# A change to a kernel

A Trainium2 kernel in raw Bass. Each change is traced through the code before it is run; then its result is given, and at the end why.

## The inputs

From the reference program:

~~~python
kernel_name = 'mk_gps_d1_gnn_r8_b77f11'
~~~

The reference program's inputs, by name, type and shape:

~~~text
x: float32 [1250, 768]
src: int32 [41250]
dst: int32 [41250]
L0_gnn_W1: float32 [768, 2048]
L0_gnn_att_src1: float32 [4, 512]
L0_gnn_att_dst1: float32 [4, 512]
L0_gnn_b1: float32 [2048]
L0_gnn_W2: float32 [2048, 768]
L0_gnn_att_src2: float32 [1, 768]
L0_gnn_att_dst2: float32 [1, 768]
L0_gnn_b2: float32 [768]
L0_mix_qkv_w: float32 [2304, 768]
L0_mix_qkv_b: float32 [2304]
L0_mix_proj_w: float32 [768, 768]
L0_mix_proj_b: float32 [768]
L0_mix_rf: float32 [256, 96]
L0_ffn_Wg: float32 [768, 4]
L0_ffn_bg: float32 [4]
L0_ffn_Wge: float32 [4, 768, 8]
L0_ffn_bge: float32 [4, 8]
L0_ffn_W1: float32 [32, 768, 384]
L0_ffn_b1: float32 [32, 384]
L0_ffn_W2: float32 [32, 384, 768]
L0_ffn_b2: float32 [32, 768]
~~~

## The kernel

This version passes the check below. Parts that the changes do not touch are left out, as marked.

~~~python
from contextlib import ExitStack
import concourse.bass as bass
from concourse import mybir
F32 = mybir.dt.float32
F16 = mybir.dt.float16
BF16 = mybir.dt.bfloat16
I32 = mybir.dt.int32
ALU = mybir.AluOpType
ACT = mybir.ActivationFunctionType
AX = mybir.AxisListType
N = 1250
NT = 10
P = N // NT
D = 768
KD = D // 128
H1 = 4
C1 = 512
F1 = H1 * C1
KF = F1 // 128
# ... lines 20 to 24 left out
RB = 5
EROWS = 324
# ... lines 27 to 31 left out
SLO = 314
# ... lines 33 to 35 left out
MD = D // MH
# ... lines 37 to 39 left out
EPG = NE // NG
NB = 4
FM = 384
KM = FM // 128
SLOT = 128
MAXT = (4 * N + NE * (SLOT - 1)) // SLOT + NE // 4
AHEAD = 3
MAX_AT = 5
XR = 3
NTAB = MAXT + AHEAD + 1
SLOPE = 0.2
# ... lines 51 to 53 left out
    def __init__(self, eng, sem):
        self.eng, self.sem, self.base, self.i, self.per, self.j = eng, sem, 0, 0, 0, 0
# ... lines 56 to 67 left out
    def __init__(self, cx, wide, rest):
        square = lambda a: a.rearrange("p (t d) -> p t d", d=P)
        self.rows = [wide[:, 0:2 * N].rearrange("p (r n) -> p r n", n=N)]
        self.cnt = [square(wide[0:P, (2 + b) * N:(3 + b) * N]) for b in range(2)]
        self.u = square(wide[0:P, 4 * N:5 * N])
        self.e = [square(rest[0:P, b * N:(b + 1) * N]) for b in range(2)]
        self.wt = [square(rest[0:P, (2 + b) * N:(3 + b) * N]) for b in range(2)]
        self.e_ready, self.exp_done, self.w_ready = (cx.sem("gat1_" + s) for s in ("e_ready", "exp_done", "w_ready"))
        self.rows_loaded = [cx.sem(f"gat1_rows_loaded{b}") for b in range(2)]
        self.c_loaded = [cx.sem(f"gat1_c_loaded{b}") for b in range(2)]
class Ctx:
    def __init__(self, nc):
        self.nc, self.sems = nc, []
    def sem(self, name):
        self.sems.append(self.nc.alloc_semaphore(name=name))
        return self.sems[-1]
    def release(self, sems):
        self.nc.clear_and_free_semaphores(sems)
        self.sems = [s for s in self.sems if s not in sems]
    def clear(self):
        self.nc.clear_and_free_semaphores(self.sems)
        self.sems = []
        with self.nc.Block(no_gpsimd_drain=True):
# ... lines 91 to 94 left out
def sb(nc, st, name, shape, dt=F32):
    return st.enter_context(nc.sbuf_tensor(name, shape, dt))
def pb(nc, st, name, shape, dt=F32):
    return st.enter_context(nc.psum_tensor(name, shape, dt))
# ... lines 99 to 128 left out
    blank, loaded, iotas, key_ready, turned, span_ready, copied = (
        cx.sem("edge_" + s) for s in
        ("blank", "loaded", "iotas", "key_ready", "turned", "span_ready", "copied"))
    dve_step = cx.sem("norm_dve_step")
# ... lines 133 to 161 left out
        T = [pb(nc, st, f"edge_T{j}", [128, EROWS]) for j in range(2)]
        block = st.enter_context(nc.Block(no_gpsimd_drain=True))
# ... lines 164 to 315 left out
def proj_phase(nc, cx, block, bank, num, num_used, wa2_step, summed, projected, attn, w, w_loaded, proj_b, gnn_b2, x, xr, x_loaded, x1_dram, ident, W2, a_src2, a_dst2, wa2, stores):
    (loaded, turned, copied_a, copied_d, biased) = (
        cx.sem("proj_" + s) for s in ("loaded", "turned", "copied_a", "copied_d", "biased"))
    a2_loaded = cx.sem("proj_a2_loaded")
    SUMS = 2 * MH
    KC = 4
    w2_loaded = [cx.sem(f"proj_w2_loaded{c}") for c in range(KF // KC)]
# ... lines 323 to 426 left out
def load_mix_weights(sp, half, c, wqkvT, qkv_b, w, brow, w_loaded, b_loaded):
    HW = D // 2
# ... lines 429 to 431 left out
def mix_phase(nc, cx, st, block, bank, rfT, rf_loaded, xnT, ident, w, brow, w_loaded, b_loaded, attn, gnn_w1, a_src, a_dst,
              wa, keyT, sloT, span_tiles, counting, ct_dram, load_second, load_proj, num, num_used, s_stored):
    HH = MH // 2
    HW = HH * MD
    A, HT = MD + 1, NT // 2
# ... lines 437 to 442 left out
     phi, exped, kv_step, kv_copied, consts, kv_opened) = (
# ... lines 444 to 451 left out
    dve_step = cx.sem(tag + "dve_step")
    a_loaded, wa_step = cx.sem(tag + "a_loaded"), cx.sem(tag + "wa_step")
    KH = KD // 2
# ... lines 455 to 477 left out
    S = bank[5][:, 0:SLO]
# ... lines 479 to 483 left out
        second = eng.value_load(spans[0:1, win:win + 1], min_val=RB, max_val=EROWS - RB)
# ... lines 485 to 514 left out
        step = Chain(dve, dve_step)
# ... lines 516 to 647 left out
    def _(pe):
# ... lines 649 to 702 left out
        def open_sums(half):
# ... lines 704 to 706 left out
            for j in range(2):
                pe.matmul(KVf[j], zero[:], vs[:].rearrange("p h a -> p (h a)"), start=True, stop=False,
                          skip_group_check=True).then_inc(kv_opened, 1)
        def numerators(half):
            pe.wait_ge(s_evac, PER * NT * (half + 1))
            with pe.Fori(0, HH // 2) as i:
# ... lines 713 to 720 left out
                for b in range(2):
                    pe.wait_ge(q_exped, i * 12 + (FEATS * half + 6 * b + 12))
                    for j in range(2):
                        pe.wait_ge(num_used, i * 4 + (SUMS * half + 2 * b + j + 1))
                        for t in range(HT):
                            tt = j * HT + t
                            for m in range(2):
                                last = pe.matmul(R[j][:, t, :], phiq[b][:, m, tt * P:(tt + 1) * P],
                                                 kv[:, bass.ds(i * 2 + b, 1), m, :], start=(m == 0), stop=(m == 1),
                                                 skip_group_check=True)
                        last.then_inc(num, 1)
        with pe.register(tag + "count_turn_pe") as count:
            pe.reg_mov(count, 1)
            for half in range(2):
# ... lines 735 to 741 left out
                for t in range(NT):
# ... lines 743 to 754 left out
                    if more:
                        gemm(2, g + 1, t + 1, v_done, v_evac)
# ... lines 757 to 763 stand in the diff
    MASK0, MAX_PER, MAX_PAIR, MT_PAIR = 1, 3, 16, 17
    J = 2 * H1
    turn_pair = lambda t: MASK0 + 4 * t // MAX_PER
# ... lines 767 to 779 stand in the diff
    c_stores = [cx.sem(f"mask_cstored{b}") for b in range(2)]
    ones_set = cx.sem("first_ones_set")
    dve_step, al_kept = cx.sem("mask_step"), cx.sem("first_al_kept")
    with ExitStack() as st:
        wide, rest = space
        w = [rest[:, 0:KD * C1].rearrange("p (k n) -> p k n", n=C1), sb(nc, st, "gnn_w1_1", [128, KD, C1])[:]]
        S1, S2, S4 = (sb(nc, st, f"first_S{i}", [128, HK, TOK]) for i in (1, 2, 4))
        WT = [[rest[:, KD * C1 + i * HK * HC:KD * C1 + (i + 1) * HK * HC].rearrange("p (k n) -> p k n", n=HC)
               for i in range(3)],
              [sb(nc, st, f"first_W1{i}", [128, HK, HC])[:] for i in (1, 2, 4)]]
# ... lines 790 to 798 left out
        T = bank[0:3]
        X = [bank[j][0:P, :] for j in (3, 4)]
        Y2, Y5, Y4 = (bank[j][0:P, :] for j in (5, 6, 7))
        width = [4, 4, 2]
        tiles = lambda bank, j, rows: bank[rows, 0:width[j] * P].rearrange("p (t d) -> p t d", d=P)
        B = lambda hd, i, j: w[hd % 2][:, i * HK:(i + 1) * HK, j * HC:(j + 1) * HC]
# ... lines 805 to 867 left out
        def _(dve):
# ... lines 869 to 874 left out
            def weight_sum(hd, i):
# ... lines 876 to 886 left out
                else:
                    dve.wait_ge(t_ready, 4 * hd + 2)
                    ins = dve.tensor_tensor(W[2], B(hd, 1, 0), W[1], ALU.subtract)
# ... lines 890 to 903 left out
            def some_largest(n, part):
                first = MAX_PER * (n - MASK0)
# ... lines 906 to 930 left out
            def slopes():
                step(dve.scalar_tensor_tensor(gat.u, gat.u, SLOPE, gat.u, ALU.mult, ALU.max))
# ... lines 933 to 935 left out
            def weights(t):
                dve.wait_ge(gat.exp_done, t + 1)
                dve.wait_ge(gat.c_loaded[t], 32)
                dve.tensor_tensor(gat.wt[t], gat.e[t], gat.cnt[t], ALU.mult).then_inc(gat.w_ready, 1)
            for n in range(PAIRS):
                hd, i = n // HT, n % HT
                tile_of(n, c11, p2_done, 0, 0, Y2)
                some_largest(n, 0)
                if n == PAIRS - 1:
                    dve.wait_ge(gat.e_ready, 1)
# ... lines 946 to 952 stand in the diff
                if n == PAIRS - 2:
                    for b in range(2):
                        dve.wait_ge(mask_stores[b], 16 * (NT // 2))
                    dve.wait_ge(al_kept, 1)
# ... lines 957 to 964 stand in the diff
                if i >= 1 and hd + 1 < H1:
                    weight_sum(hd + 1, i - 1)
                if n == MAX_PAIR - 1:
                    dve.wait_ge(maxed, H1 * NT)
# ... lines 969 to 977 left out
        def _(act):
            def keep(n, i, j, use):
# ... lines 980 to 1019 left out
        def _(pe):
            def product(bank, stationary, moving, fresh, done):
                for k in range(HK):
                    last = pe.matmul(bank[:, 0:HC], stationary(k), moving[:, k, :], start=fresh and k == 0,
                                     stop=k == HK - 1, skip_group_check=True)
                last.then_inc(done, 1)
            def first(n):
                hd, t = n // HT, n % HT
                if t == 0:
                    pe.wait_ge(w_loaded[hd % 2], 16 * (hd // 2 + 1))
                if n >= 2:
                    pe.wait_ge(x_kept, 3 * (n - 1))
                product(X[n % 2], lambda k: xnT[:, k, t * P:(t + 1) * P], B(hd, 0, 0), True, x_done)
# ... lines 1033 to 1091 left out
            for n in range(PAIRS):
# ... lines 1093 to 1104 left out
                if n == MAX_PAIR:
                    pe.wait_ge(copied, NT)
                    pe.wait_ge(m_ready, 1)
                    for j in range(3):
# ... lines 1109 to 1120 stand in the diff
    HT16 = 16 * NT // 2
    with ExitStack() as st:
        brow = sb(nc, st, "gat1_brow", [128, F1])
        rows = [gat.rows[0], sb(nc, st, "gat1_rows1", [128, 2, N])[:]]
        rden = [sb(nc, st, f"gat1_rden{b}", [P, 1]) for b in range(2)]
# ... lines 1126 to 1139 stand in the diff
                             ).then_inc(rows_loaded[b], 16)
                sp.dma_start(rows[b][:, 1, :], mT_dram[bass.ds(hd, 1), :].partition_broadcast(128)
                             ).then_inc(rows_loaded[b], 16)
            def body(hd, b, first, last):
# ... lines 1144 to 1147 left out
                for t in range(2 if first else 0, NT):
                    sp.wait_ge(w_ready, hd * NT + (t - 1))
                    rows_dma(sp, cnt[t % 2], c_dram[t, :, :].rearrange("p (t d) -> p t d", d=P), c_loaded[t % 2])
                    if first and t % 2 == 0:
                        load_second_weights(sp, t // 2 - 1, W2, w2, w2_loaded)
                    if last and t in (6, 7):
                        sp.wait_ge(stored[t - 6], (H1 - 1) * HT16 + 16)
                        sp.dma_start(first_pair[:, t - 6, :], h1T_dram[t - 6, :, :]).then_inc(first_loaded, 16)
# ... lines 1156 to 1170 stand in the diff
                    dve.wait_ge(rows_loaded[hb], (hd - hb) * 16 + 32)
                dve.wait_ge(e_ready, g)
                step(dve.tensor_tensor(u, al[:, :, bass.ds(hd, 1)].to_broadcast([P, NT, P]),
                                       rows[hb][0:P, 0:1, t * P:(t + 1) * P].to_broadcast([P, NT, P]), ALU.add))
                step(dve.scalar_tensor_tensor(u, u, SLOPE, u, ALU.mult, ALU.max))
                dve.wait_ge(w_ready, g - 1)
                dve.tensor_tensor(e[b], u, rows[hb][0:P, 1:2, t * P:(t + 1) * P].to_broadcast([P, NT, P]),
                                  ALU.subtract).then_inc(e_ready, 1)
            def weights(hd, t):
                b, g = t % 2, hd * NT + t
                dve.wait_ge(exp_done, g + 1)
                dve.wait_ge(c_loaded[b], hd * (2 * HT16) + 32 * (t // 2 + 1))
                dve.wait_ge(agg, g + 1)
                dve.tensor_tensor(wt[b], e[b], cnt[b], ALU.mult).then_inc(w_ready, 1)
            def normalise(hd, t):
# ... lines 1186 to 1194 stand in the diff
                if not (isinstance(g, int) and g == 0):
                    dve.wait_ge(elu_ready, g)
                dve.tensor_scalar(mn[b][:], o[b][:], 0.0, None, ALU.min).then_inc(mn_ready, 1)
            def elu(hd, t):
                b, g = t % 2, hd * NT + t
                dve.wait_ge(exp_mn, g + 1)
                dve.scalar_tensor_tensor(o[b][:], mn[b][:], -1.0, o[b][:], ALU.add, ALU.max).then_inc(elu_ready, 1)
            def body(hd, hb, first, last):
                for t in range(NT):
                    if t + 2 < NT:
                        scores(hd, t + 2, hb)
                    elif not last:
# ... lines 1207 to 1212 stand in the diff
                    elif not last:
                        weights(hd + 1, t + 2 - NT)
# ... lines 1215 to 1217 left out
        def _(act):
# ... lines 1219 to 1223 left out
            def body(hd, hb, first, last):
                for t in range(NT):
# ... lines 1226 to 1230 left out
                    act.wait_ge(mn_ready, hd * NT + (t + 3))
                    act.activation(mn[b][:], mn[b][:], ACT.Exp).then_inc(exp_mn, 1)
# ... lines 1233 to 1239 stand in the diff
            heads(body)
        @block.tensor
# ... lines 1242 to 1254 stand in the diff
            def turn(hd, t):
                b, g = t % 2, hd * NT + t
                pe.wait_ge(elu_ready, g + 1)
                pe.wait_ge(t_evac, g + 1)
# ... lines 1259 to 1264 stand in the diff
                    if t + 1 < NT:
# ... lines 1266 to 1271 stand in the diff
    KC, HW = 4, D // 2
    for j in range(2):
# ... lines 1274 to 1280 stand in the diff
    W = HW + 2
# ... lines 1282 to 1293 stand in the diff
        cx.sem("gat2m_" + s) for s in
        ("row_loaded", "mask_loaded", "maxed", "m_ready", "m_turned", "m_copied", "m_stored"))
    dve_step = cx.sem("gat2m_step")
    with ExitStack() as st:
        junk = sb(nc, st, "gat2p_junk", [P, N])
        alT, mT = junk[0:2, :], junk[0:1, :]
# ... lines 1300 to 1321 stand in the diff
                for i in range(2):
                    sp.wait_ge(h1_stored[i], 16 * ((H1 - 1) * HT + n + 1))
                    sp.dma_start(pair[n % 2][:, i, :], h1T_dram[2 * n + i, :, :]).then_inc(in_loaded[n % 2], 16)
            def load_mask(t):
                rows_dma(sp, mask[:, t, :], mask_dram[t, :, :], mask_loaded)
            def load_sums(n):
# ... lines 1328 to 1333 stand in the diff
                sp.wait_ge(s4_kept, 16 * (n - 1))
                load_pair(n)
                for t in range(4 * (n - 2), min(4 * (n - 1), NT)):
                    load_mask(t)
            sp.wait_ge(x_done, 3 * (HT - 1))
            sp.wait_ge(s4_kept, 16 * (HT - 1))
# ... lines 1340 to 1351 left out
            sp.wait_ge(maxed, NT)
            rows_dma(sp, cnt0, c_dram[0, :, :].rearrange("p (t d) -> p t d", d=P), c_loaded)
        @block.gpsimd
        def _(pool):
            for n in range(HT):
                pool.wait_ge(s1_ready, n + 1)
                pool.dma_start(s_dram[n, :, 0:PART], S).then_inc(s1_kept, 16)
                pool.wait_ge(s4_ready, n + 1)
                pool.dma_start(s_dram[n, :, PART:2 * PART], A(n, 0, 1)).then_inc(s4_kept, 16)
        @block.vector
        def _(dve):
            step = Chain(dve, dve_step)
            def row_sums(n):
                dve.wait_ge(in_loaded[n % 2], 32 * (n // 2 + 1))
                if n >= 1:
                    dve.wait_ge(x_done, 3 * n - 1)
                    dve.wait_ge(s4_ready, n)
                dve.tensor_tensor(S, A(n, 1, 0), A(n, 1, 1), ALU.add).then_inc(s1_ready, 1)
                dve.wait_ge(s1_ready, n + 1)
                dve.tensor_tensor(A(n, 1, 0), A(n, 0, 0), A(n, 1, 0), ALU.subtract).then_inc(s3_ready, 1)
            def row_sums_kept(n):
                dve.wait_ge(s1_kept, 16 * (n + 1))
                dve.tensor_tensor(S, S, A(n, 0, 0), ALU.subtract).then_inc(s2_ready, 1)
            def last_sum(n):
                dve.wait_ge(s2_ready, n + 1)
                dve.wait_ge(p2_done, n + 1)
                dve.tensor_tensor(A(n, 0, 1), A(n, 0, 1), S, ALU.subtract).then_inc(s4_ready, 1)
            def tile_of(n, add, done, i, j, bank, old, kept_before):
                dve.wait_ge(done, n + 1)
                if kept_before:
                    dve.wait_ge(x_kept, 3 * n + kept_before)
                dve.tensor_tensor(C(n, i, j), bank[:, 0:W], old, ALU.add).then_inc(add, 1)
            def largest(t):
                if t >= 1:
# ... lines 1386 to 1400 stand in the diff
                last_sum(n)
                if n + 1 < HT:
                    row_sums(n + 1)
# ... lines 1404 to 1451 left out
            dve.wait_ge(c12, HT)
            dve.wait_ge(c22, HT)
            dve.memset(h2[:, :, 2 * W - 2:2 * W - 1], 1.0)
        @block.scalar
        def _(act):
# ... lines 1457 to 1462 stand in the diff
                keep(n, 3, 1, 1)
            act.wait_ge(copied, 3)
            act.dma_start(al2T_dram, alT).then_inc(stored, 16)
            act.wait_ge(stored, 16)
            act.dma_start(row[:], al2T_dram[0, :].partition_broadcast(128)).then_inc(row_loaded, 16)
# ... lines 1468 to 1475 left out
        def _(pe):
            def product(bank, stationary, moving, fresh, done):
                for k in range(KH):
                    last = pe.matmul(bank[:, 0:W], stationary[:, k * P:(k + 1) * P], moving[:, k, :],
                                     start=fresh and k == 0, stop=k == KH - 1, skip_group_check=True)
                last.then_inc(done, 1)
            def first(n):
                pe.wait_ge(in_loaded[n % 2], 32 * (n // 2 + 1))
                if n >= 2:
                    pe.wait_ge(x_kept, 3 * (n - 1))
                product(X[n % 2], A(n, 0, 0), B(0, 0), True, x_done)
            def second(n):
                if n >= 1:
                    pe.wait_ge(c11, n)
                product(Y2, A(n, 0, 1), B(1, 0), True, p2_done)
            def sixth(n):
                if n == 0:
                    pe.wait_ge(t_ready, 2)
                pe.wait_ge(s2_ready, n + 1)
                pe.wait_ge(x_kept, 3 * n + 1)
                product(X[n % 2], S, T2, False, x_done)
            def seventh(n):
                if n == 0:
                    pe.wait_ge(t_ready, 3)
                pe.wait_ge(s3_ready, n + 1)
                pe.wait_ge(x_kept, 3 * n + 2)
                product(X[n % 2], A(n, 1, 0), B(0, 1), False, x_done)
            def fourth(n):
                if n == 0:
                    pe.wait_ge(t_ready, 4)
                else:
# ... lines 1507 to 1512 stand in the diff
                else:
                    pe.wait_ge(c12, n - 1)
                product(X[n % 2], kept(n)[:, 0:PART], T1, True, p5_done)
# ... lines 1516 to 1525 stand in the diff
                seventh(n)
            fifth(0)
            pe.wait_ge(c21, HT)
            pe.wait_ge(c11, HT)
# ... lines 1530 to 1534 left out
            for n in range(HT):
                third(n)
                if n == HT - 3:
                    pe.wait_ge(copied, 3)
                    pe.wait_ge(m_ready, 1)
                    for j in range(3):
                        for t in range(width[j]):
                            last = pe.transpose(T[j][0:1, t, :], m[:, 4 * j + t:4 * j + t + 1], ident[0:P, 0:P])
# ... lines 1543 to 1548 stand in the diff
    def put(self, ins):
        self.n += 1
        ins.then_inc(self.sem, 1)
        return self.n
    def after(self, n):
# ... lines 1554 to 1560 stand in the diff
    L = NG + NE
    TG = NT * NG
    CW = [384, 385]
    CONSTS = 10
    agg, summed, dve_step = (cx.sem("gat2_" + s) for s in ("agg", "summed", "dve_step"))
    (stats_done, sqrt_done, scale_ready, xn_ready, turned, t_evac, w_loaded, lg_done, lg_added, zeroed, zstored) = (
        cx.sem("rn_" + s) for s in
        ("stats_done", "sqrt_done", "scale_ready", "xn_ready", "turned", "t_evac", "w_loaded", "lg_done", "lg_added",
         "zeroed", "zstored"))
    xn_stored = [cx.sem(f"rn_stored{b}") for b in range(2)]
    (consts, exp_in, exp_out, cum_ready, counted, comb_ready, y_done, y_added, pre, cmp_zero) = (
        cx.sem("rt_" + s) for s in
# ... lines 1573 to 1578 stand in the diff
        cnt = [cnt0, sb(nc, st, "gat2_cnt1", [P, NT, P])[:]]
        rden = [sb(nc, st, f"gat2_rden{b}", [P, 1]) for b in range(2)]
# ... lines 1581 to 1607 left out
        rest = sb(nc, st, "rt_rest", [P, TG, EPG])
# ... lines 1609 to 1618 left out
        Z = [[pb(nc, st, f"gat2_Z{b}{j}", [P, CW[j]]) for j in range(2)] for b in range(2)]
        TL = [pb(nc, st, f"rn_T{j}", [128, 512]) for j in range(2)]
        T = [t[:, 0:3 * P].rearrange("p (k d) -> p k d", d=P) for t in TL]
# ... lines 1622 to 1625 left out
        block = st.enter_context(nc.Block(no_gpsimd_drain=True))
# ... lines 1627 to 1693 left out
            def step(ins):
                steps.after(steps.put(ins))
# ... lines 1696 to 1705 left out
            def weights(t):
                b = t % 2
                dve.wait_ge(exp_done, t + 1)
                dve.wait_ge(c_loaded[b], 32 * (t // 2 + 1))
                if t >= 2:
                    dve.wait_ge(agg, t - 1)
                dve.tensor_tensor(wt[b], e[b], cnt[b], ALU.mult).then_inc(w_ready, 1)
# ... lines 1713 to 2041 left out
    w1, w2 = weights
# ... lines 2043 to 2056 left out
    w1, w2 = weights
# ... lines 2058 to 2068 left out
        X = sb(nc, st, "ex_X", [SLOT, D])
# ... lines 2070 to 2077 left out
        block = st.enter_context(nc.Block(no_gpsimd_drain=True))
# ... lines 2079 to 2189 left out
            def first(n):
                e = expert_of(act, n)
                act.wait_ge(gemm2, n)
                for m in range(KM):
                    act.wait_ge(gemm1, n * KM + (m + 1))
                    act.activation(hT[:, m, :], PH[m][:], ACT.Gelu, bias=b1T[:, bass.ds(act.snap(e * KM + m), 1)]
                                   ).then_inc(h_gelu, 1)
# ... lines 2197 to 2236 left out
            def first(n, b):
                pe.wait_ge(xT_d, n + 1)
                pe.wait_ge(xT_a, n + 1)
                for m in range(KM):
                    pe.wait_ge(h_gelu, n * KM + (m + 1))
                    for k in range(KD):
                        last = pe.matmul(PH[m][:], w1[b][:, k, m * 128:(m + 1) * 128], xT[:, k, :],
                                         start=(k == 0), stop=(k == KD - 1))
                    last.then_inc(gemm1, 1)
# ... lines 2246 to 2299 left out
def build(nc, ins, out):
    x = ins["x"]
    dram = lambda name, *shape: nc.dram_tensor(name, shape, F32).ap()
    with ExitStack() as st:
        cx = Ctx(nc)
        x1_dram = dram("x1_dram", N, D)
        alT_dram = dram("alT_dram", 2 * H1, N)
        mT_dram = dram("mT_dram", H1, N)
        al2T_dram = dram("al2T_dram", 2, N)
        m2T_dram = dram("m2T_dram", 1, N)
        ct_dram = dram("ct_dram", NW * 128, SLO)
        c_dram = dram("c_dram", NT, P, N)
        mask_dram = nc.dram_tensor("mask_dram", (NT, P, N), BF16).ap()
        h1T_dram = dram("h1T_dram", NT, 128, KF * P)
        s_dram = dram("s_dram", NT // 2, 128, KF * P)
        ident = sb(nc, st, "ident", [128, 128])
        wa2 = sb(nc, st, "gnn_wa2", [128, KF, 2])
        wa = sb(nc, st, "gnn_wa", [128, KD, 2 * H1])
        with ExitStack() as st1:
            st_x = ExitStack()
            st_b = ExitStack()
            xnT = st_x.enter_context(nc.sbuf_tensor("xnT", [128, KD, N], F32, side="right"))
            with ExitStack() as st2:
# ... lines 2323 to 2356 left out
                bank = [pb(nc, st_b, f"bank{j}", [128, 512])[:] for j in range(8)]
# ... lines 2358 to 2363 left out
                x1_stored = [cx.sem(f"proj_stores{b}") for b in range(XR)]
                proj_phase(nc, cx, block, bank, num, num_used, wa2_step, summed, projected, attn, w_proj, proj_loaded,
                           ins["L0_mix_proj_b"], ins["L0_gnn_b2"], x, xr, xr_loaded, x1_dram, ident, ins["L0_gnn_W2"],
                           ins["L0_gnn_att_src2"], ins["L0_gnn_att_dst2"], wa2, x1_stored)
            al = sb(nc, st, "al", [P, NT, 2 * H1])
            h = [sb(nc, st if hd == 0 else st1, f"h_head{hd}", [128, NT, C1 + 1]) for hd in range(H1)]
            h0 = h[0][:].rearrange("p t c -> p (t c)")
# ... lines 2371 to 2388 stand in the diff
        codes = sb(nc, st, "codes", [P, NT, NE, 6], BF16)
        posm = sb(nc, st, "posm", [P, NT, NE])
# ... lines 2391 to 2397 left out
        b2s = h0[:, 2 * KF * P:2 * KF * P + D]
        b1T = sb(nc, st, "ex_b1T", [128, NE * KM])
# ... lines 2400 to 2405 stand in the diff
                 for b in range(EARLY)]
        def load_experts(eng):
            eng.dma_start(b1T[:], ins["L0_ffn_b1"]).then_inc(b1_loaded, 16)
# ... lines 2409 to 2411 left out
        with ExitStack() as st1:
            h2 = sb(nc, st1, "h2", [P, NT, D + 4])
# ... lines 2414 to 2417 left out
            u, e0, wt0, cnt0 = (scratch[0:P, i * N:(i + 1) * N].rearrange("p (t d) -> p t d", d=P) for i in range(1, 5))
            rows_loaded = cx.sem("gat2_rows_loaded")
# ... lines 2420 to 2433 stand in the diff
        expert_phase(nc, cx, ins["L0_ffn_W1"], ins["L0_ffn_W2"], (ex_w1, ex_w2), EARLY, b1T, ex_loaded, b1_loaded,
                     xn2_dram, out, out_stored, x1, comb, cT, b2s, ident, codes, posm, etab, offs, total, ntile,
                     tstart)
def kernel(**inputs):
# ... lines 2438 to 2441 left out
    ins = {k: nc.dram_tensor(f"in_{k}", a.shape, mybir.dt.from_np(a.dtype), kind="ExternalInput").ap()
# ... lines 2443 to 2447 left out
~~~

## The check

Each version is built for the chip and then run in the instruction-level simulator with its race detector on. The run must end, and the outputs must be finite and agree with the reference within bounds. A version can fail by a data race, a semaphore race, a deadlock, NaN or inf, wrong values, a read of memory that it has not written, or a refusal by the build. The simulator fills memory that was never written with NaN and refuses most reads of bytes that still belong to an earlier tile.

## Change 1, to the kernel above

~~~diff
--- before.py
+++ after.py
@@ -757,7 +757,7 @@
                     keys_values(g, not more)
                 numerators(half)
 def first_layer_phase(nc, cx, block, bank, wa2_step, summed, projected, W1, xnT, wa, ident, al, alT_dram, ct_dram, c_dram, mask_dram, mT_dram, h,
-                      space, gat, x1_stored):
+                      space, gat, x1_stored, p3_done, m_copied, x_kept):
     HC, HK, HT = C1 // 2, KD // 2, NT // 2
     PAIRS = H1 * HT
     TOK = HT * P
@@ -767,13 +767,13 @@
     mask_pair = lambda t: MASK0 + (4 * (t - 2) + 3) // MAX_PER + 1
     rows_done, rows_copied, al_turned, al_stored = (
         cx.sem("first_" + s) for s in ("rows_done", "rows_copied", "al_turned", "al_stored"))
-    s_ready, t_ready, x_done, x_kept, p2_done, p5_done, p4_done, p3_done, c11, c22, c21, c12 = (
+    s_ready, t_ready, x_done, p2_done, p5_done, p4_done, c11, c22, c21, c12 = (
         cx.sem("first_" + s) for s in
-        ("s_ready", "t_ready", "x_done", "x_kept", "p2_done", "p5_done", "p4_done", "p3_done", "c11_added", "c22_added",
+        ("s_ready", "t_ready", "x_done", "p2_done", "p5_done", "p4_done", "c11_added", "c22_added",
          "c21_added", "c12_added"))
-    rows_loaded, looped, masked, maxed, turned, copied, m_ready, m_turned, m_copied, m_stored, consts = (
+    rows_loaded, looped, masked, maxed, turned, copied, m_ready, m_turned, m_stored, consts = (
         cx.sem("mask_" + s) for s in ("rows_loaded", "looped", "masked", "maxed", "turned", "copied", "m_ready",
-                                      "m_turned", "m_copied", "m_stored", "consts"))
+                                      "m_turned", "m_stored", "consts"))
     w_loaded = [cx.sem(f"first_w_loaded{b}") for b in range(2)]
     loads = [cx.sem(f"mask_loaded{b}") for b in range(2)]
     mask_stores = [cx.sem(f"mask_mstored{b}") for b in range(2)]
@@ -946,7 +946,7 @@
                     raw_logits(1)
                 tile_of(n, c22, p5_done, 1, 1, Y5)
                 if n == PAIRS - 1:
-                    slopes()
+                    weights(0)
                 dve.wait_ge(c22, n + 1)
                 tile_of(n, c21, p4_done, 1, 0, Y4)
                 some_largest(n, 1)
@@ -957,8 +957,6 @@
                     dve.wait_ge(gat.rows_loaded[0], 32)
                     raw_logits(0)
                     slopes()
-                if n == PAIRS - 1:
-                    weights(0)
                 tile_of(n, c12, p3_done, 0, 1, Y5)
                 if n == PAIRS - 2:
                     scores(0)
@@ -1109,12 +1107,10 @@
                         for t in range(width[j]):
                             last = pe.transpose(T[j][0:H1, t * P:(t + 1) * P], m[:, 4 * j + t, :], ident[0:P, 0:P])
                         last.then_inc(m_turned, 1)
-def gat1_phase(nc, cx, b1, h, al, alT_dram, mT_dram, c_dram, h1T_dram, ident, W2, wa2, w2, w2_loaded, ext_ready,
-               first_pair, first_loaded, gat, stored, done_with):
-    agg, mn_ready, exp_mn, elu_ready, turned, t_evac, dve_step, b_loaded = (
-        cx.sem("gat1_" + s) for s in
-        ("agg", "mn_ready", "exp_mn", "elu_ready", "turned", "t_evac", "dve_step", "b_loaded"))
-    cx.release(done_with)
+def gat1_phase(nc, cx, block, bank, p3_done, m_copied, x_kept, second, agg, turned, t_evac, done_with, b1, h, al, alT_dram, mT_dram, c_dram, h1T_dram, ident, W2, wa2, w2, w2_loaded, ext_ready,
+               first_pair, first_loaded, gat, stored):
+    mn_ready, exp_mn, elu_ready, dve_step, b_loaded = (
+        cx.sem("gat1_" + s) for s in ("mn_ready", "exp_mn", "elu_ready", "dve_step", "b_loaded"))
     e_ready, exp_done, w_ready, rows_loaded, c_loaded = gat.e_ready, gat.exp_done, gat.w_ready, gat.rows_loaded, gat.c_loaded
     u, e, wt, cnt = gat.u, gat.e, gat.wt, gat.cnt
     HC = C1 // 2
@@ -1126,14 +1122,15 @@
         o = [sb(nc, st, f"gat1_o{b}", [P, C1]) for b in range(2)]
         mn = [sb(nc, st, f"gat1_mn{b}", [P, C1]) for b in range(2)]
         oT = [sb(nc, st, f"gat1_oT{b}", [128, 4, P]) for b in range(2)]
-        Z = [[pb(nc, st, f"gat1_Z{b}{j}", [P, HC + j]) for j in range(2)] for b in range(2)]
-        T = [pb(nc, st, f"gat1_T{b}", [128, 4, P]) for b in range(2)]
-        block = st.enter_context(nc.Block(no_gpsimd_drain=True))
+        Z = [[bank[2 * b + j][0:P, 0:HC + j] for j in range(2)] for b in range(2)]
+        T = [bank[j][:, 0:4 * P].rearrange("p (f d) -> p f d", d=P) for j in (5, 7)]
+        PAIRS = H1 * NT // 2
         def heads(body):
             for hd in range(H1):
                 body(hd, hd % 2, hd == 0, hd == H1 - 1)
         @block.sync
         def _(sp):
+            sp.wait_ge(p3_done, PAIRS)
             sp.dma_start(brow[:], b1.partition_broadcast(128)).then_inc(b_loaded, 16)
             def load_rows(hd, b):
                 sp.dma_start(rows[b][:, 0, :], alT_dram[bass.ds(hd + H1, 1), :].partition_broadcast(128)
@@ -1156,15 +1153,16 @@
             heads(body)
         @block.gpsimd
         def _(pool):
+            pool.wait_ge(p3_done, PAIRS)
+            cx.release(done_with)
             pool.memset(w2[:, :, D + 2:D + 4], 0.0).then_inc(ext_ready, 1)
             pool.tensor_copy(w2[:, :, D // 2:D // 2 + 2], wa2[:]).then_inc(ext_ready, 1)
         @block.vector
         def _(dve):
             step = Chain(dve, dve_step)
-            dve.sem_inc(mn_ready, 2)
+            step(dve.scalar_tensor_tensor(u, u, SLOPE, u, ALU.mult, ALU.max))
             dve.tensor_tensor(e[1], u, rows[0][0:P, 1:2, P:2 * P].to_broadcast([P, NT, P]), ALU.subtract
                               ).then_inc(e_ready, 1)
-            dve.wait_ge(b_loaded, 16)
             def scores(hd, t, hb):
                 b, g = t % 2, hd * NT + t
                 if t == 0:
@@ -1186,9 +1184,11 @@
                 b, g = t % 2, hd * NT + t
                 dve.wait_ge(agg, g + 3)
                 dve.wait_ge(turned, g + 1)
+                if hd == 0 and t == 0:
+                    dve.wait_ge(b_loaded, 16)
                 step(dve.tensor_scalar(rden[b][:], Z[b][1][:, HC:HC + 1], 1e-16, None, ALU.add))
                 step(dve.reciprocal(rden[b][:], rden[b][:]))
-                dve.scalar_tensor_tensor(o[b][:, 0:HC], Z[b][0][:], rden[b][:],
+                dve.scalar_tensor_tensor(o[b][:, 0:HC], Z[b][0], rden[b][:],
                                          brow[0:P, bass.ds(hd * C1, HC)], ALU.mult, ALU.add)
                 step(dve.scalar_tensor_tensor(o[b][:, HC:C1], Z[b][1][:, 0:HC], rden[b][:],
                                               brow[0:P, bass.ds(hd * C1 + HC, HC)], ALU.mult, ALU.add))
@@ -1207,6 +1207,8 @@
                         scores(hd + 1, t + 2 - NT, 1 - hb)
                     if first and t == 0:
                         weights(0, 1)
+                    if last and t == NT - 1:
+                        second.first_sums(dve)
                     normalise(hd, t)
                     if t + 2 < NT:
                         weights(hd, t + 2)
@@ -1233,7 +1235,7 @@
                     act.wait_ge(turned, hd * NT + (t + 3))
                     if not (first and t < 2):
                         act.wait_ge(stored[b], hd * HT16 + 16 * (t // 2))
-                    act.activation(oT[b][:], T[b][:], ACT.Copy).then_inc(t_evac, 1)
+                    act.activation(oT[b][:], T[b], ACT.Copy).then_inc(t_evac, 1)
                     act.wait_ge(t_evac, hd * NT + (t + 3))
                     act.dma_start(h1T_dram[t, :, :].rearrange("p (f d) -> p f d", d=P)[:, bass.ds(hd * 4, 4), :],
                                   oT[b][:]).then_inc(stored[b], 16)
@@ -1242,13 +1244,14 @@
         def _(pe):
             pe.sem_inc(agg, 2)
             pe.sem_inc(turned, 2)
+            pe.sem_inc(mn_ready, 2)
             def aggregate(hd, t):
                 b, g = t % 2, hd * NT + t
                 pe.wait_ge(w_ready, g + 1)
                 pe.wait_ge(mn_ready, g + 1)
                 for j in range(2):
                     for s in range(NT):
-                        last = pe.matmul(Z[b][j][:], wt[b][:, s, :],
+                        last = pe.matmul(Z[b][j], wt[b][:, s, :],
                                          h[hd][0:P, s, j * HC:(j + 1) * HC + j],
                                          start=(s == 0), stop=(s == NT - 1))
                 last.then_inc(agg, 1)
@@ -1259,6 +1262,8 @@
                 for f in range(4):
                     last = pe.transpose(T[b][:, f, :], o[b][:, f * 128:(f + 1) * 128], ident[0:P, 0:P])
                 last.then_inc(turned, 1)
+            pe.wait_ge(m_copied, 3)
+            pe.wait_ge(x_kept, 3 * PAIRS)
             aggregate(0, 0)
             def body(hd, hb, first, last):
                 for t in range(NT):
@@ -1266,6 +1271,8 @@
                         aggregate(hd, t + 1)
                     elif not last:
                         aggregate(hd + 1, 0)
+                    else:
+                        second.first_product(pe)
                     turn(hd, t)
             heads(body)
 def load_second_weights(eng, c, W2, w, w_loaded):
@@ -1274,7 +1281,7 @@
         eng.dma_start(w[:, c * KC:(c + 1) * KC, j * (HW + 2):j * (HW + 2) + HW],
                       W2[c * KC * 128:(c + 1) * KC * 128, j * HW:(j + 1) * HW].rearrange("(k p) n -> p k n", p=128)
                       ).then_inc(w_loaded, 16)
-def gat2_project_phase(nc, cx, w, w_loaded, ext_ready, h1T_dram, s_dram, mask_dram, ident, h2, al2T_dram, m2T_dram,
+def gat2_project_phase(nc, cx, block, bank, second_start, done, turned1, t_evac1, w, w_loaded, ext_ready, h1T_dram, s_dram, mask_dram, ident, h2, al2T_dram, m2T_dram,
                        x1_dram, x1_all, x1, x_loaded, rows_t, rows_loaded, first_pair, first_loaded, scratch, c_dram,
                        rows_m, u, e0, wt0, cnt0, m_loaded, e_ready, exp_done, w_ready, c_loaded, h1_stored):
     KH, HT, HW = KF // 2, NT // 2, D // 2
@@ -1282,12 +1289,13 @@
     PART = KH * P
     in_loaded = [first_loaded, cx.sem("gat2p_in1")]
     s_loaded = [cx.sem(f"gat2p_s{k}") for k in range(4)]
-    s1_ready, s2_ready, s3_ready, s4_ready, s1_kept, s4_kept, t_ready, sum_step = (
+    s2_ready, s4_ready, s1_kept, s4_kept, t1_kept = (
+        cx.sem("gat2p_" + s) for s in ("s2_ready", "s4_ready", "s1_kept", "s4_kept", "t1_kept"))
+    x_done, t_ready, s1_ready, s3_ready = (second_start.x_done, second_start.t_ready, second_start.s1_ready,
+                                           second_start.s3_ready)
+    x_kept, p2_done, p4_done, p5_done, p3_done, c11, c21, c22, c12 = (
         cx.sem("gat2p_" + s) for s in
-        ("s1_ready", "s2_ready", "s3_ready", "s4_ready", "s1_kept", "s4_kept", "t_ready", "sum_step"))
-    x_done, x_kept, p2_done, p4_done, p5_done, p3_done, c11, c21, c22, c12 = (
-        cx.sem("gat2p_" + s) for s in
-        ("x_done", "x_kept", "p2_done", "p4_done", "p5_done", "p3_done", "c11_added", "c21_added", "c22_added",
+        ("x_kept", "p2_done", "p4_done", "p5_done", "p3_done", "c11_added", "c21_added", "c22_added",
          "c12_added"))
     turned, copied, stored = (cx.sem("gat2p_" + s) for s in ("turned", "copied", "stored"))
     row_loaded, mask_loaded, maxed, m_ready, m_turned, m_copied, m_stored = (
@@ -1300,22 +1308,21 @@
         pair = [first_pair, sb(nc, st, "gat2p_hT1", [128, 2, KF * P])]
         T1 = sb(nc, st, "gat2p_W1", [128, KH, W])
         flat = x1_all[:].rearrange("p t d -> p (t d)")
-        T2, T4 = (flat[:, i * KH * W:(i + 1) * KH * W].rearrange("p (k n) -> p k n", n=W) for i in range(2))
+        T4, T2 = (flat[:, i * KH * W:(i + 1) * KH * W].rearrange("p (k n) -> p k n", n=W) for i in range(2))
         S = flat[:, 2 * KH * W:2 * KH * W + PART]
         mask = scratch[:].bitcast(BF16)[0:P].rearrange("p (t n) -> p t n", n=N)
         row = sb(nc, st, "gat2p_row", [128, N])
         big = sb(nc, st, "gat2p_big", [P, NT])
         m = sb(nc, st, "gat2p_m", [P, NT])
-        X = [pb(nc, st, f"gat2p_X{b}", [P, 512]) for b in range(2)]
-        Y2, Y4 = (pb(nc, st, f"gat2p_Y{i}", [P, 512]) for i in (2, 4))
-        T = [pb(nc, st, f"gat2p_T{j}", [2, 4, P]) for j in range(3)]
+        X = [bank[j][0:P, :] for j in (4, 6)]
+        Y2, Y4 = bank[0][0:P, :], bank[1][0:P, :]
+        T = [bank[j][0:2, 0:4 * P].rearrange("r (t d) -> r t d", d=P) for j in (2, 3, 5)]
         width = [4, 4, 2]
         B = lambda i, j: w[:, i * KH:(i + 1) * KH, j * W:(j + 1) * W]
         A = lambda n, i, j: pair[n % 2][:, i, j * PART:(j + 1) * PART]
         kept = lambda n: pair[1 - n % 4 // 2][:, n % 2, :]
         C = lambda n, i, j: h2[:, 2 * n + i, j * W:(j + 1) * W]
         al2 = h2[:, :, HW:W]
-        block = st.enter_context(nc.Block(no_gpsimd_drain=True))
         @block.sync
         def _(sp):
             def load_pair(n):
@@ -1328,6 +1335,8 @@
                 sp.wait_ge(s1_kept, 16 * (n + 1))
                 sp.wait_ge(s4_kept, 16 * (n + 1))
                 sp.dma_start(kept(n), s_dram[n, :, :]).then_inc(s_loaded[n % 4], 16)
+            sp.wait_ge(turned1, H1 * NT + 2)
+            sp.wait_ge(t_evac1, H1 * NT + 2)
             load_pair(1)
             for n in range(2, HT):
                 sp.wait_ge(x_done, 3 * (n - 1))
@@ -1386,15 +1395,12 @@
                     dve.wait_ge(maxed, t)
                 dve.tensor_tensor_reduce(out=junk[:], in0=row[0:P, :], in1=mask[:, t, :], scale=1.0, scalar=-3.0e38,
                                          op0=ALU.subtract, op1=ALU.max, accum_out=big[:, t:t + 1]).then_inc(maxed, 1)
-            dve.wait_ge(ext_ready, 2)
-            dve.wait_ge(w_loaded, 128)
-            dve.tensor_tensor(T1[:], B(0, 1), B(0, 0), ALU.subtract).then_inc(t_ready, 1)
-            row_sums(0)
             dve.wait_ge(t_ready, 1)
-            dve.tensor_tensor(T2, B(1, 1), T1[:], ALU.subtract).then_inc(t_ready, 1)
+            dve.tensor_tensor(T2, B(1, 1), second_start.T1, ALU.subtract).then_inc(t_ready, 1)
             row_sums_kept(0)
             dve.tensor_tensor(B(0, 1), B(1, 1), B(0, 1), ALU.subtract).then_inc(t_ready, 1)
             dve.wait_ge(t_ready, 2)
+            dve.wait_ge(t1_kept, 1)
             dve.tensor_tensor(T4, B(1, 0), T2, ALU.subtract).then_inc(t_ready, 1)
             for n in range(HT):
                 tile_of(n, c11, p2_done, 0, 0, Y2, C(n, 0, 0), 1)
@@ -1457,6 +1463,9 @@
             def keep(n, use, i, j):
                 act.wait_ge(x_done, 3 * n + use)
                 act.activation(C(n, i, j), X[n % 2][:, 0:W], ACT.Copy).then_inc(x_kept, 1)
+            act.wait_ge(t_ready, 1)
+            act.wait_ge(done, H1 * NT + 2)
+            act.activation(T1[:], second_start.T1, ACT.Copy).then_inc(t1_kept, 1)
             for n in range(HT):
                 keep(n, 1, 0, 0)
                 keep(n, 2, 0, 1)
@@ -1507,6 +1516,8 @@
                     pe.wait_ge(c21, n)
                 product(Y4, A(n, 1, 1), T4, True, p4_done)
             def fifth(n):
+                if n == 0:
+                    pe.wait_ge(t1_kept, 1)
                 pe.wait_ge(s_loaded[n % 4], 16 * (n // 4 + 1))
                 if n < 2:
                     pe.wait_ge(x_kept, 3 * (HT - n))
@@ -1516,10 +1527,10 @@
             def third(n):
                 pe.wait_ge(c22, n + 1)
                 product(X[n % 2], kept(n)[:, PART:2 * PART], B(1, 1), False, p3_done)
-            pe.wait_ge(ext_ready, 2)
-            pe.wait_ge(w_loaded, 128)
+            pe.wait_ge(turned1, H1 * NT + 2)
             for n in range(HT):
-                first(n)
+                if n >= 1:
+                    first(n)
                 second(n)
                 sixth(n)
                 fourth(n)
@@ -1543,6 +1554,39 @@
                         last.then_inc(m_turned, 1)
                 if n + 2 < HT:
                     fifth(n + 2)
+class SecondStart:
+    def __init__(self, cx, bank, w, h, first_pair, w_loaded, ext_ready, first_loaded):
+        self.KH, self.W = KF // 2, D // 2 + 2
+        self.PART = self.KH * P
+        flat = [t[:].rearrange("p t c -> p (t c)") for t in h]
+        size = self.KH * self.W
+        at = 2 * size - NT * (C1 + 1)
+        self.w, self.first_pair, self.bank = w, first_pair, bank
+        self.T1 = flat[1][:, 0:size].rearrange("p (k n) -> p k n", n=self.W)
+        self.S = flat[2][:, at:at + self.PART]
+        self.w_loaded, self.ext_ready, self.first_loaded = w_loaded, ext_ready, first_loaded
+        self.x_done, self.t_ready, self.s1_ready, self.s3_ready = (
+            cx.sem("gat2p_" + s) for s in ("x_done", "t_ready", "s1_ready", "s3_ready"))
+    def B(self, i, j):
+        return self.w[:, i * self.KH:(i + 1) * self.KH, j * self.W:(j + 1) * self.W]
+    def A(self, i, j):
+        return self.first_pair[:, i, j * self.PART:(j + 1) * self.PART]
+    def first_sums(self, dve):
+        dve.wait_ge(self.ext_ready, 2)
+        dve.wait_ge(self.w_loaded, 128)
+        dve.tensor_tensor(self.T1, self.B(0, 1), self.B(0, 0), ALU.subtract).then_inc(self.t_ready, 1)
+        dve.wait_ge(self.first_loaded, 32)
+        dve.tensor_tensor(self.S, self.A(1, 0), self.A(1, 1), ALU.add).then_inc(self.s1_ready, 1)
+        dve.wait_ge(self.s1_ready, 1)
+        dve.tensor_tensor(self.A(1, 0), self.A(0, 0), self.A(1, 0), ALU.subtract).then_inc(self.s3_ready, 1)
+    def first_product(self, pe):
+        pe.wait_ge(self.ext_ready, 2)
+        pe.wait_ge(self.w_loaded, 128)
+        pe.wait_ge(self.first_loaded, 32)
+        for k in range(self.KH):
+            last = pe.matmul(self.bank[0:P, 0:self.W], self.A(0, 0)[:, k * P:(k + 1) * P], self.B(0, 0)[:, k, :],
+                             start=k == 0, stop=k == self.KH - 1, skip_group_check=True)
+        last.then_inc(self.x_done, 1)
 class Steps:
     def __init__(self, eng, sem):
         self.eng, self.sem, self.n = eng, sem, 0
@@ -1554,7 +1598,7 @@
         self.eng.wait_ge(self.sem, n)
 def gat2_route_phase(nc, cx, al2, rows_m, u, e0, wt0, cnt0, e_ready, exp_done, w_ready, c_loaded, c_dram, h2, x1, x_loaded, rows_t, rows_loaded, wg, wge, bg, bge, xn2_dram,
                      out, ident, b2s, b2_loaded, b2_dram, comb, cT, codes, posm, etab, offs, total, ntile, tstart,
-                     load_experts, out_stored, spare):
+                     load_experts, out_stored, spare, done_with):
     BATCHES = ((0, 4), (4, 7), (7, 10))
     EARLY = 5
     UNITS = [((0, 1), 0), ((0, 1), 1), ((2, 3), 0), ((2, 3), 1), ((4, 5), 0), ((4, 5), 1), ((6,), 0), ((6,), 1)]
@@ -1573,6 +1617,7 @@
         ("consts", "exp_in", "exp_out", "cum_ready", "counted", "comb_ready", "y_done", "y_added", "pre", "cmp_zero"))
     tiles_ready, ends_ready, turns_ready, tab_pe = (
         cx.sem("rt_" + s) for s in ("tiles_ready", "ends_ready", "turns_ready", "tab_pe"))
+    cx.release(done_with)
     with ExitStack() as st:
         e = [e0, sb(nc, st, "gat2_e1", [P, NT, P])[:]]
         wt = [wt0, sb(nc, st, "gat2_wt1", [P, NT, P])[:]]
@@ -2371,18 +2416,20 @@
             wide, rest = sb(nc, st1, "first_wide", [128, 5 * N]), sb(nc, st1, "first_rest", [128, KD * C1 * 7 // 4])
             gat = FirstWeights(Ctx(nc), wide[:], rest[:])
             first_pair = h0[:, 0:2 * KF * P].rearrange("p (i n) -> p i n", i=2)
+            done_with = list(cx.sems)
+            p3_done, m_copied, x_kept = (cx.sem("first_" + n) for n in ("p3_done", "m_copied", "x_kept"))
             first_layer_phase(nc, cx, block, bank, wa2_step, summed, projected, ins["L0_gnn_W1"], xnT, wa, ident, al, alT_dram, ct_dram, c_dram, mask_dram,
-                              mT_dram, h, (wide[:], rest[:]), gat, x1_stored)
-            st_b.close()
-            done_with = list(cx.sems)
+                              mT_dram, h, (wide[:], rest[:]), gat, x1_stored, p3_done, m_copied, x_kept)
             st_x.close()
             shared = st.enter_context(nc.sbuf_tensor("w2_and_experts", [128, KF * (D + 4)], F32, side="right"))
             w2 = shared[:].rearrange("p (k n) -> p k n", n=D + 4)
             w2_loaded, ext_ready, first_loaded = (
                 cx.sem("gat2p_" + s) for s in ("w_loaded", "ext_ready", "first_loaded"))
             h1_stored = [cx.sem(f"gat1_stored{b}") for b in range(2)]
-            gat1_phase(nc, cx, ins["L0_gnn_b1"], h, al, alT_dram, mT_dram, c_dram, h1T_dram, ident, ins["L0_gnn_W2"],
-                       wa2, w2, w2_loaded, ext_ready, first_pair, first_loaded, gat, h1_stored, done_with)
+            second = SecondStart(cx, bank[4], w2, h, first_pair, w2_loaded, ext_ready, first_loaded)
+            agg1, turned1, t_evac1 = (cx.sem("gat1_" + n) for n in ("agg", "turned", "t_evac"))
+            gat1_phase(nc, cx, block, bank, p3_done, m_copied, x_kept, second, agg1, turned1, t_evac1, done_with, ins["L0_gnn_b1"], h, al, alT_dram, mT_dram, c_dram, h1T_dram, ident, ins["L0_gnn_W2"],
+                       wa2, w2, w2_loaded, ext_ready, first_pair, first_loaded, gat, h1_stored)
         x1_all = sb(nc, st, "x1", [128, NT, D])
         x1 = x1_all[0:P]
         x1_loaded = cx.sem("x1_loaded")
@@ -2400,6 +2447,7 @@
         W1C, W2C, EARLY = KD * FM, KM * D, 2
         ex_loaded = [cx.sem(f"ex_w_loaded{b}") for b in range(NB)]
         b1_loaded, b2_loaded, out_stored = cx.sem("ex_b1_loaded"), cx.sem("b2_loaded"), cx.sem("out_stored")
+        keep = ex_loaded + [x1_loaded, b1_loaded, b2_loaded, out_stored]
         ex_w1 = [shared[:, b * (W1C + W2C):b * (W1C + W2C) + W1C].rearrange("p (k n) -> p k n", n=FM)
                  for b in range(EARLY)]
         ex_w2 = [shared[:, b * (W1C + W2C) + W1C:(b + 1) * (W1C + W2C)].rearrange("p (k n) -> p k n", n=D)
@@ -2420,14 +2468,17 @@
             m_loaded, e_ready, exp_done, w_ready = (
                 cx.sem("gat2_" + s) for s in ("m_loaded", "e_ready", "exp_done", "w_ready"))
             c_loaded = [cx.sem(f"gat2_c_loaded{b}") for b in range(2)]
-            gat2_project_phase(nc, cx, w2, w2_loaded, ext_ready, h1T_dram, s_dram, mask_dram, ident, h2, al2T_dram,
+            keep += c_loaded
+            gat2_project_phase(nc, cx, block, bank, second, agg1, turned1, t_evac1, w2, w2_loaded, ext_ready, h1T_dram, s_dram, mask_dram, ident, h2, al2T_dram,
                                m2T_dram, x1_dram, x1_all, x1, x1_loaded, rows_t, rows_loaded, first_pair, first_loaded,
                                scratch, c_dram, rows_m, u, e0, wt0, cnt0, m_loaded, e_ready, exp_done, w_ready,
                                c_loaded[0], h1_stored)
+            st_b.close()
+            done_with = [q for q in cx.sems if q not in keep + [c_loaded[0], e_ready, exp_done, w_ready, rows_loaded]]
             gat2_route_phase(nc, cx, al2, rows_m, u, e0, wt0, cnt0, e_ready, exp_done, w_ready, c_loaded, c_dram, h2, x1, x1_loaded, rows_t, rows_loaded, ins["L0_ffn_Wg"],
                              ins["L0_ffn_Wge"], ins["L0_ffn_bg"], ins["L0_ffn_bge"], xn2_dram, out, ident, b2s,
                              b2_loaded, ins["L0_ffn_b2"], comb, cT, codes, posm, etab, offs, total, ntile, tstart,
-                             load_experts, out_stored, h0[:, 0:2 * KF * P])
+                             load_experts, out_stored, h0[:, 0:2 * KF * P], done_with)
         for b in range(EARLY, NB):
             ex_w1.append(sb(nc, st, f"ex_w1_{b}", [128, KD, FM])[:])
             ex_w2.append(sb(nc, st, f"ex_w2_{b}", [128, KM, D])[:])
~~~

### Trace

**Step 1. The hunks.**
- `first_layer_phase` receives `p3_done, m_copied, x_kept` instead of allocating them.
- At n = 19, `weights(0)` takes the place of `slopes()`. That slope moves into the opening of the vector code in `gat1_phase`.
- `gat1_phase` joins the open block. Z uses banks 0-3 and T uses banks 5 and 7. `cx.release(done_with)` runs in the Pool body, and sync and Pool wait for `p3_done` 20. `mn_ready` is seeded by PE, and the `b_loaded` wait moves.
- In the last head, t = 9 adds `second.first_sums` and `second.first_product`.
- `gat2_project_phase` joins the block too: X in banks 4 and 6, Y in 0 and 1, T in 2, 3 and 5. T2 and T4 swap places, T1 arrives by a ScalarE copy, and sync and PE gain `turned1` waits.
- `SecondStart` places T1 in h1 and S in h2. The route phase releases sems from a filtered list. `st_b.close()` moves to after the project phase.

**Step 2. Is the slope of tile 1 still applied exactly once?** At n = 18 the tail does `raw_logits(0)`, `slopes()`, `scores(0)`. At n = 19, `raw_logits(1)` writes `u`. `weights(0)` touches only `wt[0]`, `e[0]` and `cnt[0]`. Then `step(dve.scalar_tensor_tensor(u, u, SLOPE, ...))` runs once, followed by the `e[1]` subtract. Each tile gets one slope.

**Step 3. Can the earlier `weights(0)` stall?** It waits `exp_done` 1, fed by the e_ready of n = 18, and `c_loaded[0]` 32. It comes after the c22 add was issued, so the third product of pair 19 is not held behind it. It writes rest floats 2500-3750, inside the even-head weights. Pair 19 is head 3, which uses `w[1]` and `WT[1]`. No stall or overlap appears in the printed lines; ScalarE's own order there is left out.

**Step 4. PSUM on entry to gat1.** The first layer used banks 0-2 for T, 3 and 4 for X, and 5, 6, 7 for Y2, Y5, Y4. PE waits `m_copied` 3 and `x_kept` 60 before `aggregate(0, 0)`, which frees banks 0-4. Banks 5 and 7 are first written by `turn` after `elu_ready` 1. VectorE raises that after its last adds out of those banks, and the Trainium skill's PSUM page calls its queue strict FIFO. No two engines can meet in one bank.

**Step 5. Does the PE seed of `mn_ready` mix with VectorE's increments?** PE issues seeds for agg, turned and mn_ready, all before the first aggregate. VectorE's first `mn_ready` follows `dve.wait_ge(agg, g + 3)`, so agg 3, which needs the completed aggregate after the seed. ScalarE's wait for 3 can only mean 2 seeded plus one real. `weights(0, 1)` waits agg 2, satisfied by the seed.

**Step 6. SBUF reuse without the barrier.** `brow` and `rows[1]` are filled by sync after `p3_done` 20. `w2` takes 16·772·4 = 49408 bytes on the right, where `xnT` held 30000. It therefore also covers some freed left-side locals. Pool and sync touch it only after `p3_done` 20. The exact PE order of pair 19 is left out, but VectorE's order c11, c22, c21, c12 consumes p3 last. `mn`, `o` and `oT` are written after agg or turned has advanced.

**Step 7. The clear inside the block.** The sems in `done_with` are free at build time once Pool's body has been traced, so `gat2p_in1` and others may take their numbers. Is each new increment after the clear? Pool clears and then raises `ext_ready` to 2. `first_product` and `first_sums` wait for 2. Sync waits `turned1` 42, PE likewise, and ScalarE waits `t_ready` 1, all downstream. The sems of gat1 and `SecondStart` were allocated before the release. Whether every old wait in the left-out lines precedes `p3_done` 20 cannot be seen.

**Step 8. The last head, t = 9.** PE issues `first_product`, then `turn(3, 9)`; VectorE issues `first_sums`, then normalise. Both helpers wait `w_loaded` 128 (4 chunks × 2 DMAs × 16, loaded in head 0) and `first_loaded` 32. Sync loads the pair at t = 6 and 7 after w_ready 35 and 36 and stored 256. Tiles 30 and 31 provide those stores, and nothing there depends on t = 9. No cycle forms. T1 lands in h1 and S in h2; normalise(3, 8) had waited agg 41, so heads 1 and 2 are fully read.

**Step 9. S under two names.** KH·W = 8·386 = 3088 floats. `x1_all` begins where h1 began, and S there starts at float 6176. h1 holds 10·513 = 5130 floats, so `at` = 6176 − 5130 = 1046 in h2. The addresses agree if h1 and h2 are adjacent without padding. 20520 bytes is not a multiple of 32, so a 32-byte rounding would shift S by 6 floats. The Trainium skill does not say how the allocator rounds. The first read of the project S is Pool's DMA after `s1_ready` 1, of bytes written under `h_head2`. No printed line settles how the simulator's ownership check treats a handover from one raw tensor to another, so this remains the main doubt.

**Step 10. T1, T2, T4.** T4 (floats 0-3088) sits on the early T1. `dve.wait_ge(t1_kept, 1)` precedes its write, and the T2 read of T1 is done by `t_ready` 2. T2 (3088-6176) stops where S begins. ScalarE copies after `t_ready` 1 and its own `turned` 42. `fifth(0)` waits `t1_kept`. The in-place B(0, 1) update follows `t_ready` 1, and seventh waits 3. These are ordered.

**Step 11. Project phase against gat1's tail.** `load_pair(1)` waits `turned1` 42 and `t_evac1` 42. The tile 9 store from `oT` may still be in flight, but no printed wait ever covered that at this point, so the new sync waits only add order. `second(0)` writes bank 0 after `turned1` 42, which implies elu 40 and hence all Z reads. `first(0)` is skipped with x_done already 1, so `sixth(0)` accumulates onto bank 4, whose first matmul had `start`. Banks 2, 3 and 5 are used late.

**Step 12. Final release.** The filtered list keeps the expert and x1 sems, both c_loaded, e_ready, exp_done, w_ready and rows_loaded, matching the sems the route phase is passed. `h1_stored` reaches 320 through `load_pair(4)`. `st_b.close()` ends the block before this clear.

**Step 13. Weighing.** Every removed barrier has a wait in its place in the printed lines. The riskiest new access is Pool's DMA out of S in `x1_all` of bytes written through h2. `s1_ready` orders it, and the `at` arithmetic closes the address for tightly packed tensors. If the packing or ownership differs, the failure would be a refused or stale read. The forecast is that the version passes, with moderate confidence.

Verdict before the run: it passes the check (chance of passing: 63 in 100).

### Result

The version failed with a data race.

~~~text
RaceCondition: Single-core race (core 0)
READ(h_head0) without proper synchronization with prior op WRITE(h_head0) which is Pool instruction #21, but this READ is only synchronized with Pool instructions through #20.
Prior Instruction I-19471 :  PL Memset out=[dt.float32@h_head0_set+512:[[5130, 128], [513, 10]]] mode=Const constant=1065353216  update:S[first_ones_set]++1
Current Instruction I-22440 :  PE Matmult out=[dt.float32@bank1_set:[[512, 125], [1, 257]]] in=[dt.float32@h_head0_set+256:[[5130, 125], [1, 257]], dt.float32@first_rest_set+2500:[[5376, 125], [1, 125]]] start_tensor_calc=True stop_tensor_calc=False tile_size=(128, 128) tile_position=(0, 0) 
~~~

## Trying a fix

The PE matmul reads `h_head0` floats 256-512 and accumulates in bank 1: it is j = 1 of `aggregate(0, 0)`. Float 512 of each row is the ones column, set by Pool instruction #21, the Memset that raises `first_ones_set`. PE is known to have seen Pool only through #20. Its waits there, `m_copied` 3, `x_kept` 60, `w_ready` 1 and `mn_ready` 1, carry no later compute from Pool. The old block boundary ordered it; joining the open block removed that. The repair must order every head's ones column before the first aggregate. The total of `ones_set` is left out, so its count would be a guess. Pool's two `ext_ready` increments follow the first layer's Pool work in queue order, and each core does its shares in order, so PE can wait for those.

~~~diff
--- before.py
+++ after.py
@@ -1265,4 +1265,5 @@
             pe.wait_ge(m_copied, 3)
             pe.wait_ge(x_kept, 3 * PAIRS)
+            pe.wait_ge(ext_ready, 2)
             aggregate(0, 0)
             def body(hd, hb, first, last):
~~~

`ext_ready` 2 comes after Pool's Memset #21 and, likely, after the other heads' ones columns. Pool raises it after `p3_done` 20, which PE has already issued, so no cycle forms, and `ext_ready` is outside `done_with`. No memory or semaphore is added. The remaining risk is a second fault hidden by this early one: the h2 offset of S, the reuse of freed SBUF, or a semaphore clear. These keep confidence moderate. Chance of passing: 62 in 100.

The patched version read memory that it had not written, or went out of bounds.

~~~text
RuntimeError: Attempt to read data for sbuf tensor x1 (id: 100) accessed memory that's potentially conflicting with
  - mix_w (line 96, 
~~~

### A second try, on top of the first

The race of the first try no longer shows; the run now stops on another fault that it likely hid. A read under `x1` meets bytes that belong to `mix_w` and perhaps to others: the message is cut after "line 96,". In the printed project phase T2 and T4 are written through `x1_all` before they are read, and T1 is read as `second_start.T1`. Only S differs: `first_sums` writes it through h2 from float 1046, then Pool's DMA and `row_sums_kept(0)` read it as floats 6176-7176 of `x1_all`, with no write under that name. Padding after the 5130 floats of h1 would shift it too, likely onto bytes never rewritten. Step 9 raised both doubts. The repair can give S one name and one address throughout: `second_start.S`.

~~~diff
--- before.py
+++ after.py
@@ -1311,5 +1311,5 @@
         flat = x1_all[:].rearrange("p t d -> p (t d)")
         T4, T2 = (flat[:, i * KH * W:(i + 1) * KH * W].rearrange("p (k n) -> p k n", n=W) for i in range(2))
-        S = flat[:, 2 * KH * W:2 * KH * W + PART]
+        S = second_start.S
         mask = scratch[:].bitcast(BF16)[0:P].rearrange("p (t n) -> p t n", n=N)
         row = sb(nc, st, "gat2p_row", [128, N])
~~~

Every printed use of S now takes the handle that `first_sums` wrote, so Pool's first read meets its own bytes whatever the padding. S ends near float 7176 of `x1`, inside its 7680, and T2 ends at 6176, so nothing new overlaps and the waits are unchanged. T1 already reads through a closed tensor in this way. The risks are another read across names in the left-out lines, or a race or semaphore fault further on. Chance of passing: 64 in 100.

The patched version passed the check.

The pass confirms both edits together; no chip ran them. `pe.wait_ge(ext_ready, 2)` orders #21 but more than needed: `aggregate(0, 0)` now also waits for Pool's clear and its two `w2` writes, giving up that overlap. `S = second_start.S` gives writer and readers one handle and gives up nothing of the change. The message of the first try points to a shifted address, not the name alone: `first_sums` wrote all of S through h2, so with only the name in conflict it could not name `mix_w`; the second edit likely puts the address right too. The place of the other heads' memsets is a guess at left-out lines. The first try asked too much in saying that every head's ones column must come before the first aggregate: each need only come before the first aggregate of its own head.

## Why change 1 failed

The rule comes from the message; the architecture page of the Trainium skill adds that engines run independently and order only through semaphores. Before the change gat1 opened its own `nc.Block`, and that boundary, likely a join of all engines, protected the read. On a chip a late memset would spoil the denominators. Whether it could be that late is not run.

The second rule comes from the check: most reads are refused where the bytes still belong to another tensor. Data carried from one raw tensor into a later one is safest read through the handle that wrote it, which also keeps the address right if the allocator pads.

The trace in hindsight. What step 4 says of the banks holds, but it took PE's new waits and asked only which PSUM banks they free. Step 6, on SBUF without the barrier, looked only at memory that is reused. Neither asked who writes the SBUF operands of the first aggregate. Step 13 then claimed "Every removed barrier has a wait in its place", which is false for the ones column.

The printed code pointed at it. `h` is allocated with `C1 + 1` columns, and `normalise` takes `Z[b][1][:, HC:HC + 1]` as the denominator. `ones_set = cx.sem("first_ones_set")` names a producer in the first layer, yet `gat1_phase` was not passed that semaphore.

The doubt of step 9 about S was sound: once the first fault was mended, a read under `x1` was refused, and the patched version, with S under one handle, passed. Step 13 named that risk too, but weighed it too lightly. The arithmetic of step 9 for tight packing and the counts in steps 8, 11 and 12 hold on a recount.

To carry over. When a change merges two blocks and so drops the boundary between them, list for each engine every operand that the earlier phase wrote, SBUF constants and extra columns included, and find the wait that carries its writer before the operand is first used. A semaphore of the earlier phase that the later one does not receive is a place to look. Where data crosses from one tensor's lifetime into another's, keep the handle that wrote it instead of recomputing its address.
